# Feed-forward phase: a starting offset on the down-projection and accumulate semaphores, with the waits that use them

A Trainium2 kernel in raw Bass, reviewed for correctness before it was run.

## The reference

~~~python
import numpy as np
import jax
import jax.numpy as jnp
def _softmax(x, axis=-1):
    return jax.nn.softmax(x, axis=axis)
def _gelu(x):
    return jax.nn.gelu(x, approximate=True)
def _silu(x):
    return jax.nn.silu(x)
def _sigmoid(x):
    return jax.nn.sigmoid(x)
def _layernorm(x, axis=-1, eps=1e-05):
    m = jnp.mean(x, axis=axis, keepdims=True)
    v = jnp.var(x, axis=axis, keepdims=True)
    return (x - m) / jnp.sqrt(v + eps)
def _scatter_add(tgt, idx, src, axis=0):
    return tgt.at[idx].add(src)
def _segment_sum(src, seg, n):
    return jax.ops.segment_sum(src, seg, n)
kernel_name = 'mk_conv_attn_hybrid_d2_conv_nhwc1024_r4_ac42e3'
def setup_inputs(seed: int=0):
    np.random.seed(seed)
    _w = jnp.asarray
    def _rec_inputs():
        import jax
        import jax.numpy as jnp
        _gk = jax.random.key(seed)
        x = -7.109e-05 + 0.9999 * jax.random.normal(jax.random.fold_in(_gk, 1), (16, 16, 16, 256), jnp.float32)
        return x
    x = _rec_inputs()
    def _L0_conv_setup():
        import jax, jax.numpy as jnp
        import numpy as np
        import math
        B, T, IN_CH, OUT_CH, L = (16, 16, 16, 16, 256)
        MODES = 16
        HEADS = 4
        MIDCH = 32
        C_CONST = 1.0
        def timestep_embedding(t, dim):
            half = dim // 2
            freqs = jnp.exp(-math.log(10000.0) * jnp.arange(half, dtype=jnp.float32) / half)
            args = t[:, None] * freqs[None, :]
            return jnp.concatenate([jnp.sin(args), jnp.cos(args)], axis=-1)
        key = jax.random.key(seed)
        k1, k2, k3, k4 = jax.random.split(key, 4)
        scale_w = 1.0 / (IN_CH * OUT_CH)
        scale_e = 1.0 / (MIDCH * MODES)
        x = jax.random.normal(k1, (B, T, IN_CH, L), dtype=jnp.float32)
        t = jax.random.uniform(k2, (T,), dtype=jnp.float32) * 1000.0
        weights1 = scale_w * jax.random.uniform(k3, (IN_CH, OUT_CH, MODES, 2), dtype=jnp.float32)
        ke_weights = scale_e * jax.random.uniform(k4, (HEADS, MIDCH // HEADS, 2 * MODES), dtype=jnp.float32)
        ke_bias = jnp.zeros((1, 1, 2 * MODES), dtype=jnp.float32)
        return {'x': x, 't': t, 'weights1': weights1, 'ke_weights': ke_weights, 'ke_bias': ke_bias}
    _L0_conv_all = _L0_conv_setup()
    _L0_conv_in = {k: v for k, v in _L0_conv_all.items() if k in ('t', 'weights1', 'ke_weights', 'ke_bias')}
    del _L0_conv_all
    def _L1_attn_setup():
        import jax, jax.numpy as jnp
        import numpy as np
        D_MODEL = 256
        key = jax.random.key(seed)
        kx, kq, kk, kv, ko = jax.random.split(key, 5)
        s = 1.0 / np.sqrt(D_MODEL)
        return {'x': jax.random.normal(kx, (4, 1024, D_MODEL), dtype=jnp.float32), 'W_q': jax.random.normal(kq, (D_MODEL, D_MODEL), dtype=jnp.float32) * s, 'W_k': jax.random.normal(kk, (D_MODEL, D_MODEL), dtype=jnp.float32) * s, 'W_v': jax.random.normal(kv, (D_MODEL, D_MODEL), dtype=jnp.float32) * s, 'W_o': jax.random.normal(ko, (D_MODEL, D_MODEL), dtype=jnp.float32) * s}
    _L1_attn_all = _L1_attn_setup()
    _L1_attn_in = {k: v for k, v in _L1_attn_all.items() if k in ('W_q', 'W_k', 'W_v', 'W_o')}
    del _L1_attn_all
    def _L1_ffn_setup():
        import jax, jax.numpy as jnp
        import numpy as np
        B, S, D = (4, 512, 256)
        E, K = (8, 2)
        DFF = 4 * D
        key = jax.random.key(seed)
        k1, k2, k3, k4 = jax.random.split(key, 4)
        x = jax.random.normal(k1, (B, S, D), dtype=jnp.float32)
        router_w = jax.random.normal(k2, (D, E), dtype=jnp.float32) * (1.0 / np.sqrt(D))
        w_fc = jax.random.normal(k3, (E, D, DFF), dtype=jnp.float32) * (1.0 / np.sqrt(D))
        w_proj = jax.random.normal(k4, (E, DFF, D), dtype=jnp.float32) * (1.0 / np.sqrt(DFF))
        return {'x': x, 'router_w': router_w, 'w_fc': w_fc, 'w_proj': w_proj}
    _L1_ffn_all = _L1_ffn_setup()
    _L1_ffn_in = {k: v for k, v in _L1_ffn_all.items() if k in ('router_w', 'w_fc', 'w_proj')}
    del _L1_ffn_all
    return {'x': x, 'L0_conv_t': _L0_conv_in['t'], 'L0_conv_weights1': _L0_conv_in['weights1'], 'L0_conv_ke_weights': _L0_conv_in['ke_weights'], 'L0_conv_ke_bias': _L0_conv_in['ke_bias'], 'L1_attn_W_q': _L1_attn_in['W_q'], 'L1_attn_W_k': _L1_attn_in['W_k'], 'L1_attn_W_v': _L1_attn_in['W_v'], 'L1_attn_W_o': _L1_attn_in['W_o'], 'L1_ffn_router_w': _L1_ffn_in['router_w'], 'L1_ffn_w_fc': _L1_ffn_in['w_fc'], 'L1_ffn_w_proj': _L1_ffn_in['w_proj']}
def reference(x, L0_conv_t, L0_conv_weights1, L0_conv_ke_weights, L0_conv_ke_bias, L1_attn_W_q, L1_attn_W_k, L1_attn_W_v, L1_attn_W_o, L1_ffn_router_w, L1_ffn_w_fc, L1_ffn_w_proj):
    import jax
    import jax.numpy as jnp
    def _L0_conv_ref(x, t, weights1, ke_weights, ke_bias):
        import jax, jax.numpy as jnp
        import numpy as np
        import math
        B, T, IN_CH, OUT_CH, L = (16, 16, 16, 16, 256)
        MODES = 16
        HEADS = 4
        MIDCH = 32
        C_CONST = 1.0
        def timestep_embedding(t, dim):
            half = dim // 2
            freqs = jnp.exp(-math.log(10000.0) * jnp.arange(half, dtype=jnp.float32) / half)
            args = t[:, None] * freqs[None, :]
            return jnp.concatenate([jnp.sin(args), jnp.cos(args)], axis=-1)
        emb = timestep_embedding(t, MIDCH)
        thc = emb.reshape(T, HEADS, MIDCH // HEADS)
        thm = jnp.einsum('thc,hcm->thm', thc, ke_weights)
        thm = jnp.tile(thm, (1, IN_CH // HEADS, 1)) + ke_bias
        wt = thm.reshape(T, IN_CH, MODES, 2)
        w_temb = wt[..., 0] + 1j * wt[..., 1]
        w = weights1[..., 0] + 1j * weights1[..., 1]
        x_ft = jnp.fft.rfft(x, axis=-1)[..., :MODES]
        out = x_ft * w_temb[None]
        out = jnp.einsum('btix,iox->btox', out, w)
        norm = jnp.einsum('tix,iox->tox', jnp.abs(w_temb), jnp.abs(w)) + 1e-12
        norm = jax.nn.relu(norm / C_CONST - 1.0) + 1.0
        out = out / norm[None]
        nf = L // 2 + 1
        out_ft = jnp.zeros((B, T, OUT_CH, nf), dtype=out.dtype).at[..., :MODES].set(out)
        return jnp.fft.irfft(out_ft, n=L, axis=-1)
    def _L1_attn_ref(x, W_q, W_k, W_v, W_o):
        import jax, jax.numpy as jnp
        import numpy as np
        D_MODEL = 256
        B, T, D = x.shape
        q = jnp.einsum('btd,ed->bte', x, W_q)
        k = jnp.einsum('btd,ed->bte', x, W_k)
        v = jnp.einsum('btd,ed->bte', x, W_v)
        scale = 1.0 / jnp.sqrt(jnp.asarray(D, x.dtype))
        scores = jnp.einsum('bqd,bkd->bqk', q, k) * scale
        causal = jnp.tril(jnp.ones((T, T), dtype=bool))
        scores = jnp.where(causal, scores, -jnp.inf)
        att = jax.nn.softmax(scores, axis=-1)
        y = jnp.einsum('bqk,bkd->bqd', att, v)
        out = jnp.einsum('btd,ed->bte', y, W_o)
        return out
    def _L1_ffn_ref(x, router_w, w_fc, w_proj):
        import jax, jax.numpy as jnp
        import numpy as np
        B, S, D = (4, 512, 256)
        E, K = (8, 2)
        DFF = 4 * D
        b, s, d = x.shape
        flat_x = x.reshape(b * s, d)
        router_logits = flat_x @ router_w
        router_probs = jax.nn.softmax(router_logits, axis=-1)
        topk_w, topk_idx = jax.lax.top_k(router_probs, K)
        topk_w = topk_w / jnp.sum(topk_w, axis=-1, keepdims=True)
        combine = jnp.sum(jax.nn.one_hot(topk_idx, E, dtype=flat_x.dtype) * topk_w[..., None], axis=1)
        out = jnp.zeros_like(flat_x)
        for e in range(E):
            h = jax.nn.gelu(flat_x @ w_fc[e], approximate=False)
            out = out + combine[:, e:e + 1] * (h @ w_proj[e])
        return out.reshape(b, s, d)
    def _gn(v, G=32, eps=1e-05):
        B_, H_, W_, C_ = v.shape
        g = v.reshape(B_, H_, W_, G, C_ // G)
        m = jnp.mean(g, axis=(1, 2, 4), keepdims=True)
        s = jnp.var(g, axis=(1, 2, 4), keepdims=True)
        return ((g - m) / jnp.sqrt(s + eps)).reshape(v.shape)
    def _ln_c(v, eps=1e-06):
        m = jnp.mean(v, axis=-1, keepdims=True)
        s = jnp.var(v, axis=-1, keepdims=True)
        return (v - m) / jnp.sqrt(s + eps)
    def _ln_t(v, eps=1e-05):
        m = jnp.mean(v, axis=-1, keepdims=True)
        s = jnp.var(v, axis=-1, keepdims=True)
        return (v - m) / jnp.sqrt(s + eps)
    def _to_tokens(v):
        B_, H_, W_, C_ = v.shape
        return v.reshape(B_, H_ * W_, C_)
    def _from_tokens(t, like):
        return t.reshape(like.shape)
    x = x + _L0_conv_ref(_gn(x), L0_conv_t, L0_conv_weights1, L0_conv_ke_weights, L0_conv_ke_bias)
    t = _to_tokens(x)
    t = t + _L1_attn_ref(_ln_t(t), L1_attn_W_q, L1_attn_W_k, L1_attn_W_v, L1_attn_W_o)
    t = t + _L1_ffn_ref(_ln_t(t), L1_ffn_router_w, L1_ffn_w_fc, L1_ffn_w_proj)
    x = _from_tokens(t, x)
    return x
_drawn_inputs = setup_inputs
def setup_inputs(seed=0):
    import zlib
    import numpy as np
    out = dict(_drawn_inputs(seed))
    spreads = {'L0_conv_ke_bias': (0.0, 0.8)}
    factors = {'L0_conv_t': 43.902, 'L0_conv_weights1': 8.0, 'L0_conv_ke_weights': 200.0}
    for name, (base, spread) in spreads.items():
        noise = np.random.default_rng([zlib.crc32(name.encode()), seed]).standard_normal(out[name].shape)
        drawn = base * np.exp(spread * noise) if base else spread * noise
        out[name] = jnp.asarray(drawn.astype(out[name].dtype))
    for name, factor in factors.items():
        out[name] = (out[name] * factor).astype(out[name].dtype)
    return out
~~~

## The kernel before

This version passed the check below.

~~~python
from contextlib import ExitStack
import numpy as np
import concourse.bass as bass
from concourse import mybir
F32 = mybir.dt.float32
ALU = mybir.AluOpType
ACT = mybir.ActivationFunctionType
AX_X = mybir.AxisListType.X
P = 128
B, HT, WI, D = 16, 16, 16, 256
TOK = B * HT * WI
SEQ = HT * WI
NT = TOK // P
DH = D // P
MODES = 16
MC = 2 * MODES
NG = WI * MC // P
HEADS, MIDCH = 4, 32
GN_EPS, LN_EPS = 1e-5, 1e-5
E, DFF = 8, 1024
FC = DFF // P
TT = 512
NTT = TOK // TT
MASKED = -1e30
MAGIC = 1.5 * 2.0 ** 23
TWO_PI = 2.0 * np.pi
PI_LOW = 3.1415925
def two_pi_parts():
    parts, rest = [], TWO_PI
    for _ in range(3):
        step = 2.0 ** (np.floor(np.log2(rest)) - 8)
        parts.append(float(np.floor(rest / step) * step))
        rest -= parts[-1]
    return parts + [float(np.float32(rest))]
def constants():
    l = np.arange(D)
    x = np.arange(MODES)
    angle = 2 * np.pi * np.outer(l, x) / D
    dft = np.stack([np.cos(angle), -np.sin(angle)], axis=-1).reshape(D, MC)
    weight = np.where(x == 0, 1.0, 2.0)[:, None] / D
    idft = np.stack([np.cos(angle.T) * weight, -np.sin(angle.T) * weight], axis=1).reshape(MC, D)
    same_mode = np.repeat(np.repeat(np.eye(MODES), 2, 0), 2, 1)
    c, c2 = np.arange(MC)[:, None] % 2, np.arange(MC)[None, :] % 2
    sign_r = np.where((c == 1) & (c2 == 0), -1.0, 1.0)
    sign_i = np.where((c == 0) & (c2 == 1), 1.0, -1.0)
    masks = np.stack([same_mode * sign_r, same_mode * sign_i, same_mode * (c == 0)], axis=1)
    masks = np.tile(masks, (4, 1, 1))
    q, k = np.arange(P)[:, None], np.arange(P)[None, :]
    causal = np.concatenate([np.zeros((P, P)), np.where(k <= q, 0.0, MASKED)], axis=1)
    half = MIDCH // 2
    steps = -np.float32(np.log(10000.0)) * np.arange(half, dtype=np.float32) / np.float32(half)
    freqs = np.exp(steps.astype(np.float64)).astype(np.float32)
    angles = np.stack([np.tile(freqs, 2), np.repeat([1.0, 0.0], half), np.repeat([0.0, 1.0], half)], axis=1)
    f = np.float32
    return {
        "c_dft": dft.astype(f), "c_idft": idft.astype(f), "c_masks": masks.astype(f),
        "c_causal": causal.astype(f), "c_ident": np.eye(P, dtype=f),
        "c_group": np.kron(np.eye(P // 8), np.full((8, 8), 1 / 8)).astype(f),
        "c_angles": angles.astype(f),
    }
def hybrid_block(nc, x_tok_d, x_ch_d, t_d, mixr_w_d, mixi_w_d, temb_rw_d, temb_iw_d, bias_d, wq_d, wk_d, wv_d, wo_t_d,
                 router_d, w_fc_d, w_proj_d, c_dft_d, c_idft_d, c_masks_d, c_causal_d, c_ident_d, c_group_d,
                 c_angles_d, out_d):
    with ExitStack() as ctx:
        def sb(name, shape, dt=F32):
            return ctx.enter_context(nc.sbuf_tensor(name, shape, dt))
        def ps(name):
            return ctx.enter_context(nc.psum_tensor(name, [P, 512], F32))
        def sem(name):
            return ctx.enter_context(nc.semaphore(name))
        x = sb("x", [P, NT, D])
        xc = sb("xc", [P, DH, TOK])
        ident = sb("ident", [P, P])
        causal = sb("causal", [P, SEQ])
        dft = sb("dft", [P, DH, MC])
        idft = sb("idft", [MC, D])
        masks = sb("masks", [P, 3, MC])
        group = sb("group", [P, P])
        angles = sb("angles", [MIDCH, 3])
        wq, wk, wv, wo_t = (sb(n, [P, DH, D]) for n in ("wq", "wk", "wv", "wo_t"))
        router = sb("router", [P, DH, E])
        mixr_w = sb("mixr_w", [P, NG, WI, 2])
        mixi_w = sb("mixi_w", [P, NG, WI, 2])
        mix_r = sb("mix_r", [P, NG, WI, MODES, 2])
        mix_i = sb("mix_i", [P, NG, WI, MODES, 2])
        mix_abs = sb("mix_abs", [P, NG, WI, MODES, 2])
        sq = sb("sq", [P, NG * WI, 2])
        wabs = sb("wabs", [P, NG * WI])
        temb_rw = sb("temb_rw", [MIDCH, P])
        temb_iw = sb("temb_iw", [MIDCH, P])
        bias = sb("bias", [P, 2])
        t_row = sb("t_row", [MIDCH, HT])
        ang = sb("ang", [MIDCH, 4, HT])
        emb = sb("emb", [MIDCH, HT])
        temb = sb("temb", [P, 2, HT])
        tsq = sb("tsq", [P, 2, HT])
        tabs = sb("tabs", [P, HT])
        inv = sb("inv", [P, NG * HT])
        gst = sb("gst", [P, 8, 6])
        gmv = sb("gmv", [P, 8, 2])
        ggm = sb("ggm", [P, 8, 2])
        gtmp = sb("gtmp", [P, 3, 8])
        zr = sb("zr", [P, NG, B, HT])
        zi = sb("zi", [P, NG, B, HT])
        spec = sb("spec", [MC, TOK])
        qk_w = sb("qk_w", [P, DH, D])
        vo_w = sb("vo_w", [P, DH, D])
        spec_b = sb("spec_b", [MC, SEQ])
        st1, st2 = sb("st1", [P, 2, 6]), sb("st2", [P, 2, 6])
        mv1, mv2 = sb("mv1", [P, 2, 2]), sb("mv2", [P, 2, 2])
        rs1, rs2 = sb("rs1", [P, 2]), sb("rs2", [P, 2])
        xn = sb("xn", [P, 2, D])
        xn2 = sb("xn2", [P, 2, D])
        xn_t = sb("xn_t", [P, DH, SEQ])
        xn2_t = sb("xn2_t", [P, DH, SEQ])
        g_t = sb("g_t", [P, DH, SEQ])
        v_b = sb("v_b", [P, 2, D])
        s_b = sb("s_b", [P, 3 * P])
        p_b = sb("p_b", [P, 3 * P])
        p_t = sb("p_t", [P, 3 * P])
        nmax = sb("nmax", [P, 2])
        rsum = sb("rsum", [P, 2])
        rinv = sb("rinv", [P, 2])
        logits = sb("logits", [P, NT, E])
        hot = sb("hot", [P, 4, NT, E])
        top = sb("top", [P, 4, NT])
        combine = sb("combine", [P, NT, E])
        fc = sb("fc", [P, DH, DFF])
        proj = sb("proj", [P, FC, D])
        h = sb("h", [P, FC, TT])
        psT1, psT2, psG, psV, psS, psP, psO, psI = banks = [ps(n) for n in (
            "psT1", "psT2", "psG", "psV", "psS", "psP", "psO", "psI")]
        ld_emb, ld_x, ld_qkvo, ld_gn, ld_conv, ld_attn = (
            sem(n) for n in ("ld_emb", "ld_x", "ld_qkvo", "ld_gn", "ld_conv", "ld_attn"))
        ld_xc = [sem(f"ld_xc{c}") for c in range(4)]
        emb_step, emb_ready, sin_ready, temb_mm, temb_step, temb_ready = (
            sem(n) for n in ("emb_step", "emb_ready", "sin_ready", "temb_mm", "temb_step", "temb_ready"))
        mix_built, wabs_step, wabs_ready, norm_mm, inv_step, inv_ready = (
            sem(n) for n in ("mix_built", "wabs_step", "wabs_ready", "norm_mm", "inv_step", "inv_ready"))
        qkvo_mm, qkvo_ready = sem("qkvo_mm"), sem("qkvo_ready")
        gn_step, gn_stats, gn_mm, gn_done = (sem(n) for n in ("gn_step", "gn_stats", "gn_mm", "gn_done"))
        dft_mm, z_ready, mix_mm, spec_ready = (sem(n) for n in ("dft_mm", "z_ready", "mix_mm", "spec_ready"))
        spec_copied, idft_mm, x1_ready, ln1_step, xn_ready = (
            sem(n) for n in ("spec_copied", "idft_mm", "x1_ready", "ln1_step", "xn_ready"))
        t1_mm, xnt_ready, g_mm, gt_ready, v_mm, v_ready, s_mm = (
            sem(n) for n in ("t1_mm", "xnt_ready", "g_mm", "gt_ready", "v_mm", "v_ready", "s_mm"))
        s_masked, nmax_ready, probs_ready, pt_mm, pt_ready, pv_mm, rinv_ready = (
            sem(n) for n in ("s_masked", "nmax_ready", "probs_ready", "pt_mm", "pt_ready", "pv_mm", "rinv_ready"))
        x2_ready, ln2_step, xn2_ready, t2_mm, xn2t_ready, r_mm, logits_ready, xn2t_kept = (
            sem(n) for n in ("x2_ready", "ln2_step", "xn2_ready", "t2_mm", "xn2t_ready", "r_mm", "logits_ready", "xn2t_kept"))
        csel_ready, top_exp = sem("csel_ready"), sem("top_exp")
        idle = sb("idle", [P, 1])
        power, power_ready = sb("power", [P, 2, NG * WI]), sem("power_ready")
        gn_rs, rs1_ready, rs2_ready = sem("gn_rs"), sem("rs1_ready"), sem("rs2_ready")
        csel = sb("csel", [P, 4])
        rank = sb("rank", [P, NT, E])
        top_step, ld_w, up_mm, h_ready, down_mm, added, out_done = (
            sem(n) for n in ("top_step", "ld_w", "up_mm", "h_ready", "down_mm", "added", "out_done"))
        block = ctx.enter_context(nc.Block())
        @block.sync
        def _(sp):
            sp.dma_start(t_row[:, :], t_d.rearrange("(a t) -> a t", a=1).broadcast_to([MIDCH, HT])).then_inc(ld_emb, 16)
            sp.dma_start(angles[:, :], c_angles_d).then_inc(ld_emb, 16)
            sp.dma_start(temb_rw[:, :], temb_rw_d).then_inc(ld_emb, 16)
            sp.dma_start(temb_iw[:, :], temb_iw_d).then_inc(ld_emb, 16)
            sp.dma_start(bias[:, :], bias_d).then_inc(ld_emb, 16)
            sp.dma_start(group[:, :], c_group_d).then_inc(ld_gn, 16)
            for c in range(4):
                n = TOK // 4
                sp.dma_start(xc[:, :, c * n:(c + 1) * n],
                             x_ch_d.rearrange("(h p) n -> p h n", p=P)[:, :, c * n:(c + 1) * n]).then_inc(ld_xc[c], 16)
            sp.dma_start(x[:, :, :], x_tok_d.rearrange("(n p) d -> p n d", p=P)).then_inc(ld_x, 16)
            with sp.Fori(0, E) as e:
                sp.wait_ge(down_mm, e * (4 * NTT))
                sp.dma_start(fc[:, :, :], w_fc_d[bass.ds(e, 1)].rearrange("a (h p) f -> p (a h) f", p=P)).then_inc(ld_w, 16)
                sp.dma_start(proj[:, :, :], w_proj_d[bass.ds(e, 1)].rearrange("a (c p) d -> p (a c) d", p=P)).then_inc(ld_w, 16)
            sp.wait_ge(added, E * NTT * 4)
            sp.dma_start(out_d.rearrange("(n p) d -> p n d", p=P), x[:, :, :]).then_inc(out_done, 16)
            sp.wait_ge(out_done, 16)
        @block.gpsimd
        def _(pool):
            nc.gpsimd.memset(power[:, 0, :], 0.5).then_inc(power_ready, 1)
            nc.gpsimd.memset(power[:, 1, :], -0.5).then_inc(power_ready, 1)
            pool.wait_ge(power_ready, 2)
            pool.wait_ge(ld_conv, 16 * 4)
            for src, dst, m in ((mixr_w, mix_r, 0), (mixi_w, mix_i, 1)):
                for g in range(NG):
                    nc.gpsimd.tensor_tensor(
                        dst[:, g], src[:, g].unsqueeze(2).broadcast_to([P, WI, MODES, 2]),
                        masks[:, m].rearrange("p (a x c) -> p a x c", a=1, c=2).broadcast_to([P, WI, MODES, 2]),
                        ALU.mult).then_inc(mix_built, 1)
            pool.wait_ge(wabs_step, 2)
            nc.gpsimd.tensor_tensor(wabs[:, :], wabs[:, :], power[:, 0, :], ALU.pow).then_inc(wabs_ready, 1)
            pool.wait_ge(wabs_ready, 1)
            for g in range(NG):
                nc.gpsimd.tensor_tensor(
                    mix_abs[:, g], wabs[:, g * WI:(g + 1) * WI].rearrange("p (o x c) -> p o x c", x=1, c=1).broadcast_to([P, WI, MODES, 2]),
                    masks[:, 2].rearrange("p (a x c) -> p a x c", a=1, c=2).broadcast_to([P, WI, MODES, 2]),
                    ALU.mult).then_inc(mix_built, 1)
            pool.wait_ge(temb_step, 4)
            nc.gpsimd.tensor_tensor(tabs[:, :], tabs[:, :], power[:, 0, 0:HT], ALU.pow).then_inc(temb_ready, 1)
            with pool.Fori(0, 4) as c:
                pool.wait_ge(gn_step, c * 7 + 7)
                nc.gpsimd.tensor_tensor(gtmp[:, 2, :], gtmp[:, 2, :], power[:, 1, 0:8], ALU.pow).then_inc(gn_rs, 1)
            def rsqrt(b, rs, step, ready):
                pool.wait_ge(step, b * 5 + 5)
                nc.gpsimd.tensor_tensor(rs[:, :], rs[:, :], power[:, 1, 0:2], ALU.pow).then_inc(ready, 1)
            def copy_spec(b):
                pool.wait_ge(idft_mm, b)
                nc.gpsimd.tensor_copy(spec_b[:, :], spec[:, bass.ds(b * SEQ, SEQ)]).then_inc(spec_copied, 1)
            ln1, ln2 = (rs1, ln1_step, rs1_ready), (rs2, ln2_step, rs2_ready)
            pool.wait_ge(spec_ready, WI)
            nc.gpsimd.tensor_copy(spec_b[:, :], spec[:, 0:SEQ]).then_inc(spec_copied, 1)
            copy_spec(1)
            rsqrt(0, *ln1)
            copy_spec(2)
            rsqrt(1, *ln1)
            with pool.Fori(2, B - 1) as k:
                copy_spec(k + 1)
                rsqrt(k, *ln1)
                rsqrt(k - 2, *ln2)
            rsqrt(B - 1, *ln1)
            rsqrt(B - 3, *ln2)
            rsqrt(B - 2, *ln2)
            rsqrt(B - 1, *ln2)
        @block.scalar
        def _(act):
            act.dma_start(mixr_w[:, :, :, :], mixr_w_d).then_inc(ld_conv, 16)
            act.dma_start(mixi_w[:, :, :, :], mixi_w_d).then_inc(ld_conv, 16)
            act.dma_start(masks[:, :, :], c_masks_d).then_inc(ld_conv, 16)
            act.dma_start(dft[:, :, :], c_dft_d.rearrange("(h p) m -> p h m", p=P)).then_inc(ld_conv, 16)
            for dst, src in ((wq, wq_d), (wk, wk_d), (wv, wv_d), (wo_t, wo_t_d)):
                act.dma_start(dst[:, :, :], src.rearrange("(h p) d -> p h d", p=P)).then_inc(ld_qkvo, 16)
            act.dma_start(ident[:, :], c_ident_d).then_inc(ld_attn, 16)
            act.dma_start(idft[:, :], c_idft_d).then_inc(ld_attn, 16)
            act.dma_start(causal[:, :], c_causal_d).then_inc(ld_attn, 16)
            act.dma_start(router[:, :, :], router_d.rearrange("(h p) e -> p h e", p=P)).then_inc(ld_attn, 16)
            act.wait_ge(emb_ready, 1)
            nc.scalar.activation(emb[:, :], ang[:, 0, :], ACT.Sin).then_inc(sin_ready, 1)
            for w, bank in ((qk_w, psG), (vo_w, psV)):
                act.wait_ge(qkvo_mm, 1 if w is qk_w else 2)
                nc.scalar.activation(w[:, :, :], bank[:, :], ACT.Copy).then_inc(qkvo_ready, 1)
            def front(b):
                act.wait_ge(t1_mm, b + 1)
                if not isinstance(b, int) or b > 0:
                    act.wait_ge(s_mm, b)
                nc.scalar.activation(xn_t[:, :, :], psT1[:, :], ACT.Copy).then_inc(xnt_ready, 1)
                act.wait_ge(g_mm, b + 1)
                nc.scalar.activation(g_t[:, :, :], psG[:, :], ACT.Copy, scale=float(D) ** -0.5).then_inc(gt_ready, 1)
            def values(b):
                act.wait_ge(v_mm, b + 1)
                if not isinstance(b, int) or b > 0:
                    act.wait_ge(pv_mm, b)
                nc.scalar.activation(v_b[:, :, :], psV[:, :], ACT.Copy).then_inc(v_ready, 1)
            def softmax(b):
                act.wait_ge(nmax_ready, b + 1)
                if not isinstance(b, int) or b > 0:
                    act.wait_ge(pt_mm, b)
                    act.wait_ge(rinv_ready, b)
                nc.scalar.activation(p_b[:, 0:P], s_b[:, 0:P], ACT.Exp, bias=nmax[:, 0:1],
                                     accum_out=rsum[:, 0:1]).then_inc(probs_ready, 1)
                nc.scalar.activation(p_b[:, P:3 * P], s_b[:, P:3 * P], ACT.Exp, bias=nmax[:, 1:2],
                                     accum_out=rsum[:, 1:2]).then_inc(probs_ready, 1)
            front(0)
            values(0)
            softmax(0)
            with act.Fori(1, B) as b:
                front(b)
                values(b)
                softmax(b)
            act.wait_ge(top_step, 13)
            nc.scalar.activation(top[:, 3, :], top[:, 2, :], ACT.Exp).then_inc(top_exp, 1)
            with act.Fori(0, E * NTT) as n:
                for f in range(FC):
                    act.wait_ge(up_mm, n * FC + f + 1)
                    if f == 0:
                        act.wait_ge(down_mm, n * 4)
                    nc.scalar.activation(h[:, f, :], banks[f % 4][:, :], ACT.Gelu).then_inc(h_ready, 1)
        @block.vector
        def _(dve):
            steps = [0]
            def link(ins):
                steps[0] += 1
                ins.then_inc(emb_step, 1)
                dve.wait_ge(emb_step, steps[0])
            v = nc.vector
            def alone(s, value):
                dve.wait_ge(s, value)
                v.memset(idle[:, :], 0.0)
            dve.wait_ge(ld_emb, 16 * 5)
            a, turns, near = ang[:, 0, :], ang[:, 1, :], ang[:, 2, :]
            link(v.tensor_scalar(a, t_row[:, :], angles[:, 0:1], None, ALU.mult))
            link(v.tensor_scalar(turns, a, 1 / TWO_PI, MAGIC, ALU.mult, ALU.add))
            link(v.tensor_scalar(turns, turns, MAGIC, None, ALU.subtract))
            for part in two_pi_parts():
                link(v.scalar_tensor_tensor(a, turns, -part, a, ALU.mult, ALU.add))
            link(v.tensor_scalar(a, a, PI_LOW, -PI_LOW, ALU.min, ALU.max))
            link(v.scalar_tensor_tensor(near, a, -1.0, a, ALU.mult, ALU.min))
            link(v.tensor_scalar(near, near, np.pi / 2, angles[:, 2:3], ALU.add, ALU.mult))
            v.scalar_tensor_tensor(a, a, angles[:, 1:2], near, ALU.mult, ALU.add).then_inc(emb_ready, 1)
            dve.wait_ge(ld_conv, 16 * 4)
            flat = mixr_w[:, :, :, :].rearrange("p g o c -> p (g o) c")
            v.tensor_tensor(sq[:, :, :], flat, flat, ALU.mult).then_inc(wabs_step, 1)
            dve.wait_ge(wabs_step, 1)
            v.tensor_tensor(wabs[:, :], sq[:, :, 0], sq[:, :, 1], ALU.add).then_inc(wabs_step, 1)
            dve.wait_ge(temb_mm, 1)
            for c in range(2):
                v.tensor_scalar(temb[:, c, :], psT1[:, c * HT:(c + 1) * HT], bias[:, c:c + 1], None,
                                ALU.add).then_inc(temb_step, 1)
            dve.wait_ge(temb_step, 2)
            v.tensor_tensor(tsq[:, :, :], temb[:, :, :], temb[:, :, :], ALU.mult).then_inc(temb_step, 1)
            dve.wait_ge(temb_step, 3)
            v.tensor_tensor(tabs[:, :], tsq[:, 0, :], tsq[:, 1, :], ALU.add).then_inc(temb_step, 1)
            dve.wait_ge(norm_mm, 1)
            v.tensor_scalar(inv[:, :], psI[:, 0:NG * HT], 1e-12, 1.0, ALU.add, ALU.max).then_inc(inv_step, 1)
            dve.wait_ge(inv_step, 1)
            v.reciprocal(inv[:, :], inv[:, :]).then_inc(inv_ready, 1)
            PER = 7
            for c in range(4):
                dve.wait_ge(ld_xc[c], 16)
                tiles = [(b, hh) for b in range(4) for hh in range(DH)]
                for j, (b, hh) in enumerate(tiles):
                    ins = v.bn_stats(gst[:, j, :], xc[:, hh, c * 1024 + b * SEQ:c * 1024 + (b + 1) * SEQ])
                ins.then_inc(gn_step, 1)
                dve.wait_ge(gn_step, c * PER + 1)
                for j in range(8):
                    ins = v.bn_aggr(gmv[:, j, :], gst[:, j, :])
                ins.then_inc(gn_step, 1)
                dve.wait_ge(gn_step, c * PER + 2)
                mean, var = gmv[:, :, 0], gmv[:, :, 1]
                v.tensor_tensor(gtmp[:, 0, :], mean, mean, ALU.mult).then_inc(gn_step, 1)
                dve.wait_ge(gn_step, c * PER + 3)
                v.tensor_tensor(var, var, gtmp[:, 0, :], ALU.add).then_inc(gn_stats, 1)
                dve.wait_ge(gn_mm, c + 1)
                v.tensor_copy(ggm[:, :, :], psT2[:, 0:16]).then_inc(gn_step, 1)
                dve.wait_ge(gn_step, c * PER + 4)
                v.tensor_tensor(gtmp[:, 1, :], ggm[:, :, 0], ggm[:, :, 0], ALU.mult).then_inc(gn_step, 1)
                dve.wait_ge(gn_step, c * PER + 5)
                v.tensor_tensor(gtmp[:, 2, :], ggm[:, :, 1], gtmp[:, 1, :], ALU.subtract).then_inc(gn_step, 1)
                dve.wait_ge(gn_step, c * PER + 6)
                v.tensor_scalar(gtmp[:, 2, :], gtmp[:, 2, :], GN_EPS, None, ALU.add).then_inc(gn_step, 1)
                dve.wait_ge(gn_rs, c + 1)
                for j, (b, hh) in enumerate(tiles):
                    at = xc[:, hh, c * 1024 + b * SEQ:c * 1024 + (b + 1) * SEQ]
                    v.tensor_scalar(at, at, ggm[:, j, 0:1], gtmp[:, 2, j:j + 1], ALU.subtract,
                                    ALU.mult).then_inc(gn_done, 1)
            dve.wait_ge(temb_ready, 1)
            for g in range(NG):
                dve.wait_ge(dft_mm, g + 1)
                for z, c in ((zr, 0), (zi, 1)):
                    v.tensor_tensor(z[:, g, :, :], banks[g][:, 0:B * HT],
                                    temb[:, c:c + 1, :].broadcast_to([P, B, HT]), ALU.mult).then_inc(z_ready, 1)
            dve.wait_ge(inv_ready, 1)
            for o in range(WI):
                og, j = o // 4, o % 4
                if j == 0:
                    dve.wait_ge(mix_mm, og + 1)
                rows = slice(32 * j, 32 * j + 32)
                v.tensor_tensor(spec[:, :].rearrange("p (b t o) -> p b t o", b=B, o=WI)[:, :, :, o],
                                banks[4 + og][rows, 0:B * HT],
                                inv[rows, og * HT:(og + 1) * HT].unsqueeze(1).broadcast_to([32, B, HT]),
                                ALU.mult).then_inc(spec_ready, 1)
            def norm(b, rows, st, mv, rs, outs, step, rs_ready, ready, read, first):
                for s in range(2):
                    v.bn_stats(st[:, s, :], rows[:, s, :]).then_inc(step, 1)
                alone(step, b * 5 + 2)
                for s in range(2):
                    v.bn_aggr(mv[:, s, :], st[:, s, :]).then_inc(step, 1)
                dve.wait_ge(step, b * 5 + 4)
                v.tensor_scalar(rs[:, :], mv[:, :, 1], LN_EPS, None, ALU.add).then_inc(step, 1)
                dve.wait_ge(rs_ready, b + 1)
                if not first:
                    dve.wait_ge(read, b)
                for s in range(2):
                    v.tensor_scalar(outs[:, s, :], rows[:, s, :], mv[:, s, 0:1], rs[:, s:s + 1],
                                    ALU.subtract, ALU.mult).then_inc(ready, 1)
            def tiles_of(b):
                return x[:, bass.ds(b * 2, 2), :]
            def conv_out(b, first=False):
                dve.wait_ge(idft_mm, b + 1)
                v.tensor_tensor(tiles_of(b), psI[:, :], tiles_of(b), ALU.add).then_inc(x1_ready, 1)
                alone(x1_ready, b + 1)
                norm(b, tiles_of(b), st1, mv1, rs1, xn, ln1_step, rs1_ready, xn_ready, t1_mm, first)
            def mask_and_max(b, first=False):
                dve.wait_ge(s_mm, b + 1)
                if not first:
                    dve.wait_ge(probs_ready, b * 2)
                v.tensor_tensor(s_b[:, 0:P], psS[:, 0:P], causal[:, P:2 * P], ALU.add).then_inc(s_masked, 1)
                v.tensor_tensor(s_b[:, P:3 * P], psS[:, P:3 * P], causal[:, :], ALU.add).then_inc(s_masked, 1)
                dve.wait_ge(s_masked, b * 2 + 2)
                v.tensor_reduce(nmax[:, 0:1], s_b[:, 0:P], AX_X, ALU.max, negate=True)
                v.tensor_reduce(nmax[:, 1:2], s_b[:, P:3 * P], AX_X, ALU.max, negate=True).then_inc(nmax_ready, 1)
            def probs_out(b):
                dve.wait_ge(pt_mm, b + 1)
                v.tensor_copy(p_t[:, :], psP[:, 0:3 * P]).then_inc(pt_ready, 1)
                dve.wait_ge(probs_ready, b * 2 + 2)
                v.reciprocal(rinv[:, :], rsum[:, :]).then_inc(rinv_ready, 1)
            def attn_out(b, first=False):
                dve.wait_ge(pv_mm, b + 1)
                dve.wait_ge(rinv_ready, b + 1)
                rows = tiles_of(b)
                for s in range(2):
                    v.scalar_tensor_tensor(rows[:, s, :], psO[:, s * D:(s + 1) * D], rinv[:, s:s + 1], rows[:, s, :],
                                           ALU.mult, ALU.add).then_inc(x2_ready, 1)
                alone(x2_ready, b * 2 + 2)
                norm(b, rows, st2, mv2, rs2, xn2, ln2_step, rs2_ready, xn2_ready, t2_mm, first)
            def router_in(b, first=False):
                dve.wait_ge(t2_mm, b + 1)
                if not first:
                    dve.wait_ge(r_mm, b)
                v.tensor_copy(xn2_t[:, :, :], psT2[:, :]).then_inc(xn2t_ready, 1)
                dve.wait_ge(xn2t_ready, b + 1)
                v.tensor_copy(xc[:, :, bass.ds(b * SEQ, SEQ)], xn2_t[:, :, :]).then_inc(xn2t_kept, 1)
            def logits_out(b):
                dve.wait_ge(r_mm, b + 1)
                v.tensor_copy(logits[:, bass.ds(b * 2, 2), :], psT2[:, 0:2 * E]).then_inc(logits_ready, 1)
            dve.wait_ge(ld_x, 16)
            dve.wait_ge(ld_attn, 16 * 4)
            conv_out(0, True)
            conv_out(1)
            mask_and_max(0, True)
            probs_out(0)
            conv_out(2)
            attn_out(0, True)
            mask_and_max(1)
            router_in(0, True)
            logits_out(0)
            probs_out(1)
            conv_out(3)
            attn_out(1)
            mask_and_max(2)
            with dve.Fori(3, B - 1) as k:
                router_in(k - 2)
                logits_out(k - 2)
                probs_out(k - 1)
                conv_out(k + 1)
                attn_out(k - 1)
                mask_and_max(k)
            router_in(B - 3)
            logits_out(B - 3)
            probs_out(B - 2)
            attn_out(B - 2)
            mask_and_max(B - 1)
            router_in(B - 2)
            logits_out(B - 2)
            probs_out(B - 1)
            attn_out(B - 1)
            router_in(B - 1)
            logits_out(B - 1)
            stp = [0]
            def then(ins):
                stp[0] += 1
                ins.then_inc(top_step, 1)
                dve.wait_ge(top_step, stp[0])
            dve.wait_ge(logits_ready, B)
            for e in range(E):
                ins = v.memset(rank[:, :, e], float(E - e))
            then(ins)
            def wide(a):
                return a.unsqueeze(2).broadcast_to([P, NT, E])
            l1 = logits[:, :, :]
            for n in range(2):
                best, key, one, cand = top[:, n, :], top[:, 2, :], hot[:, n], hot[:, 2]
                then(v.tensor_reduce(best, l1, AX_X, ALU.max))
                then(v.tensor_tensor(cand, l1, wide(best), ALU.is_equal))
                then(v.tensor_tensor(cand, cand, rank[:, :, :], ALU.mult))
                then(v.tensor_reduce(key, cand, AX_X, ALU.max))
                then(v.tensor_tensor(one, cand, wide(key), ALU.is_equal))
                if n == 0:
                    then(v.scalar_tensor_tensor(hot[:, 3], one, -3e38, l1, ALU.mult, ALU.add))
                    l1 = hot[:, 3]
            then(v.tensor_tensor(top[:, 2, :], top[:, 1, :], top[:, 0, :], ALU.subtract))
            dve.wait_ge(top_exp, 1)
            then(v.tensor_scalar(top[:, 0, :], top[:, 3, :], 1.0, None, ALU.add))
            then(v.reciprocal(top[:, 0, :], top[:, 0, :]))
            then(v.tensor_tensor(top[:, 1, :], top[:, 3, :], top[:, 0, :], ALU.mult))
            then(v.tensor_tensor(hot[:, 0], hot[:, 0], wide(top[:, 0, :]), ALU.mult))
            then(v.tensor_tensor(hot[:, 1], hot[:, 1], wide(top[:, 1, :]), ALU.mult))
            then(v.tensor_tensor(combine[:, :, :], hot[:, 0], hot[:, 1], ALU.add))
            with dve.Fori(0, E) as e:
                with dve.Fori(0, NTT) as m:
                    for s in range(4):
                        dve.wait_ge(down_mm, (e * NTT + m) * 4 + s + 1)
                        row = x[:, bass.ds(m * 4 + s, 1), :].rearrange("p a d -> p (a d)")
                        v.tensor_copy(csel[:, s:s + 1], combine[:, bass.ds(m * 4 + s, 1), bass.ds(e, 1)].rearrange("p a d -> p (a d)")).then_inc(csel_ready, 1)
                        dve.wait_ge(csel_ready, (e * NTT + m) * 4 + s + 1)
                        v.scalar_tensor_tensor(row, banks[4 + s][:, 0:D], csel[:, s:s + 1], row, ALU.mult, ALU.add).then_inc(added, 1)
        @block.tensor
        def _(pe):
            mm = nc.tensor.matmul
            pe.wait_ge(ld_qkvo, 16 * 4)
            for w, m, bank in ((wq, wk, psG), (wv, wo_t, psV)):
                for a in range(DH):
                    for e in range(DH):
                        ins = mm(bank[:, a * D:(a + 1) * D], w[:, e, a * P:(a + 1) * P], m[:, e, :],
                                 start=(e == 0), stop=(e == DH - 1))
                ins.then_inc(qkvo_mm, 1)
            pe.wait_ge(ld_emb, 16 * 5)
            pe.wait_ge(sin_ready, 1)
            mm(psT1[:, 0:HT], temb_rw[:, :], emb[:, :], start=True, stop=True)
            mm(psT1[:, HT:2 * HT], temb_iw[:, :], emb[:, :], start=True, stop=True).then_inc(temb_mm, 1)
            pe.wait_ge(mix_built, 3 * NG)
            pe.wait_ge(temb_ready, 1)
            for og in range(NG):
                for g in range(NG):
                    ins = mm(psI[:, og * HT:(og + 1) * HT],
                             mix_abs[:, g, og * 4:(og + 1) * 4].rearrange("p o x c -> p (o x c)"), tabs[:, :],
                             start=(g == 0), stop=(g == NG - 1))
            ins.then_inc(norm_mm, 1)
            pe.wait_ge(ld_gn, 16)
            with pe.Fori(0, 4) as c:
                pe.wait_ge(gn_stats, c + 1)
                mm(psT2[:, 0:16], group[:, :], gmv[:, :, :], start=True, stop=True).then_inc(gn_mm, 1)
            pe.wait_ge(ld_conv, 16 * 4)
            pe.wait_ge(gn_done, NT)
            pe.wait_ge(qkvo_ready, 2)
            for g in range(NG):
                for j in range(4):
                    for hh in range(DH):
                        ins = mm(banks[g][32 * j:32 * j + 32, 0:B * HT], dft[:, hh, :],
                                 xc[:, hh, :].rearrange("p (n i) -> p i n", i=WI)[:, 4 * g + j, :],
                                 start=(hh == 0), stop=(hh == DH - 1))
                ins.then_inc(dft_mm, 1)
            pe.wait_ge(inv_ready, 1)
            for og in range(NG):
                for g in range(NG):
                    for n, (w, z) in enumerate(((mix_r, zr), (mix_i, zi))):
                        if og == 0:
                            pe.wait_ge(z_ready, 2 * g + n + 1)
                        ins = mm(banks[4 + og][:, 0:B * HT],
                                 w[:, g, og * 4:(og + 1) * 4].rearrange("p o x c -> p (o x c)"),
                                 z[:, g].rearrange("p b t -> p (b t)"), start=(g == 0 and n == 0),
                                 stop=(g == NG - 1 and n == 1))
                ins.then_inc(mix_mm, 1)
            pe.wait_ge(ld_attn, 16 * 4)
            def idft_of(b, first=False):
                pe.wait_ge(spec_copied, b + 1)
                if not first:
                    pe.wait_ge(x1_ready, b)
                for s in range(2):
                    ins = mm(psI[:, s * D:(s + 1) * D], spec_b[:, s * P:(s + 1) * P], idft[:, :], start=True, stop=True)
                ins.then_inc(idft_mm, 1)
            def transposes(b, rows, bank, ready, done, bank_read, first=False):
                pe.wait_ge(ready, b * 2 + 2)
                if not first:
                    pe.wait_ge(bank_read, b)
                for hh in range(DH):
                    for s in range(2):
                        ins = nc.tensor.transpose(bank[:, hh * SEQ + s * P:hh * SEQ + (s + 1) * P],
                                                  rows[:, s, hh * P:(hh + 1) * P], ident[:, :])
                ins.then_inc(done, 1)
            def project(b, first=False):
                pe.wait_ge(xnt_ready, b + 1)
                if not first:
                    pe.wait_ge(gt_ready, b)
                for a in range(DH):
                    for hh in range(DH):
                        ins = mm(psG[:, a * SEQ:(a + 1) * SEQ], qk_w[:, hh, a * P:(a + 1) * P], xn_t[:, hh, :],
                                 start=(hh == 0), stop=(hh == DH - 1))
                ins.then_inc(g_mm, 1)
                if not first:
                    pe.wait_ge(v_ready, b)
                for s in range(2):
                    for hh in range(DH):
                        ins = mm(psV[:, s * D:(s + 1) * D], xn_t[:, hh, s * P:(s + 1) * P], vo_w[:, hh, :],
                                 start=(hh == 0), stop=(hh == DH - 1))
                ins.then_inc(v_mm, 1)
            def route(b, first=False):
                pe.wait_ge(xn2t_ready, b + 1)
                for s in range(2):
                    for hh in range(DH):
                        ins = mm(psT2[:, s * E:(s + 1) * E], xn2_t[:, hh, s * P:(s + 1) * P],
                                 router[:, hh, :], start=(hh == 0), stop=(hh == DH - 1))
                ins.then_inc(r_mm, 1)
            def scores(b, first=False):
                pe.wait_ge(gt_ready, b + 1)
                if not first:
                    pe.wait_ge(s_masked, b * 2)
                for s in range(2):
                    for hh in range(DH):
                        ins = mm(psS[:, s * P:(2 * s + 1) * P], g_t[:, hh, s * P:(s + 1) * P],
                                 xn_t[:, hh, 0:(s + 1) * P], start=(hh == 0), stop=(hh == DH - 1))
                ins.then_inc(s_mm, 1)
            def probs_t(b, first=False):
                pe.wait_ge(probs_ready, b * 2 + 2)
                if not first:
                    pe.wait_ge(pt_ready, b)
                for n in range(3):
                    ins = nc.tensor.transpose(psP[:, n * P:(n + 1) * P], p_b[:, n * P:(n + 1) * P], ident[:, :])
                ins.then_inc(pt_mm, 1)
            def attend(b, first=False):
                pe.wait_ge(pt_ready, b + 1)
                pe.wait_ge(v_ready, b + 1)
                if not first:
                    pe.wait_ge(x2_ready, b * 2)
                mm(psO[:, 0:D], p_t[:, 0:P], v_b[:, 0, :], start=True, stop=True)
                mm(psO[:, D:2 * D], p_t[:, P:2 * P], v_b[:, 0, :], start=True, stop=False)
                mm(psO[:, D:2 * D], p_t[:, 2 * P:3 * P], v_b[:, 1, :], start=False, stop=True).then_inc(pv_mm, 1)
            t1 = (xn, psT1, xn_ready, t1_mm, xnt_ready)
            t2 = (xn2, psT2, xn2_ready, t2_mm, logits_ready)
            idft_of(0, True)
            transposes(0, *t1, True)
            project(0, True)
            idft_of(1)
            scores(0, True)
            transposes(1, *t1)
            project(1)
            probs_t(0, True)
            idft_of(2)
            attend(0, True)
            scores(1)
            transposes(2, *t1)
            transposes(0, *t2, True)
            project(2)
            route(0, True)
            probs_t(1)
            idft_of(3)
            attend(1)
            scores(2)
            with pe.Fori(3, B - 1) as k:
                transposes(k, *t1)
                transposes(k - 2, *t2)
                project(k)
                route(k - 2)
                probs_t(k - 1)
                idft_of(k + 1)
                attend(k - 1)
                scores(k)
            transposes(B - 1, *t1)
            transposes(B - 3, *t2)
            project(B - 1)
            route(B - 3)
            probs_t(B - 2)
            attend(B - 2)
            scores(B - 1)
            transposes(B - 2, *t2)
            route(B - 2)
            probs_t(B - 1)
            attend(B - 1)
            transposes(B - 1, *t2)
            route(B - 1)
            pe.wait_ge(logits_ready, B)
            pe.wait_ge(x2_ready, 2 * B)
            pe.wait_ge(xn2t_kept, B)
            with pe.Fori(0, E) as e:
                with pe.Fori(0, NTT) as m:
                    pe.wait_ge(ld_w, e * 32 + 32)
                    for f in range(FC):
                        if f >= 4:
                            pe.wait_ge(h_ready, (e * NTT + m) * FC + f - 3)
                        for hh in range(DH):
                            ins = mm(banks[f % 4][:, :], fc[:, hh, f * P:(f + 1) * P], xc[:, hh, bass.ds(m * TT, TT)],
                                     start=(hh == 0), stop=(hh == DH - 1))
                        ins.then_inc(up_mm, 1)
                    pe.wait_ge(h_ready, (e * NTT + m) * FC + FC)
                    for s in range(4):
                        pe.wait_ge(added, (e * NTT + m) * 4)
                        for f in range(FC):
                            ins = mm(banks[4 + s][:, 0:D], h[:, f, s * P:(s + 1) * P], proj[:, f, :],
                                     start=(f == 0), stop=(f == FC - 1))
                        ins.then_inc(down_mm, 1)
def laid_out(i):
    f = {n: np.asarray(a) for n, a in i.items()}
    flat = f["x"].reshape(TOK, D)
    w = f["L0_conv_weights1"]
    swapped = w[..., ::-1]
    mixr = np.stack([w, swapped], axis=3)
    mixi = np.stack([swapped, w], axis=3)
    def rows(a):
        return np.ascontiguousarray(a.transpose(0, 2, 3, 1, 4).reshape(NG, P, WI, 2).transpose(1, 0, 2, 3))
    ke = f["L0_conv_ke_weights"]
    temb_w = []
    for c in range(2):
        full = np.zeros((HEADS, MIDCH // HEADS, HEADS, MODES, 2), ke.dtype)
        for hd in range(HEADS):
            full[hd, :, hd] = ke[hd, :, c::2, None]
        temb_w.append(full.reshape(MIDCH, P))
    kb = f["L0_conv_ke_bias"].reshape(MODES, 2)
    bias = np.broadcast_to(kb[None, :, None, :], (4, MODES, 2, 2)).reshape(P, 2)
    return {
        "x_tok": flat, "x_ch": flat.T, "t": f["L0_conv_t"], "mixr_w": rows(mixr), "mixi_w": rows(mixi),
        "temb_rw": temb_w[0], "temb_iw": temb_w[1], "bias": bias, "wq": f["L1_attn_W_q"], "wk": f["L1_attn_W_k"],
        "wv": f["L1_attn_W_v"], "wo_t": f["L1_attn_W_o"].T, "router": f["L1_ffn_router_w"],
        "w_fc": f["L1_ffn_w_fc"], "w_proj": f["L1_ffn_w_proj"],
    }
def kernel(**inputs):
    import concourse.bacc as bacc
    from concourse.bass_utils import run_bass_kernel_spmd
    nc = bacc.Bacc("TRN2", target_bir_lowering=False, num_devices=1)
    arrays, args = {}, []
    for name, a in {**laid_out(inputs), **constants()}.items():
        a = np.ascontiguousarray(a)
        arrays["in_" + name] = a
        args.append(nc.dram_tensor("in_" + name, a.shape, mybir.dt.from_np(a.dtype), kind="ExternalInput").ap())
    args.append(nc.dram_tensor("out", (TOK, D), F32, kind="ExternalOutput").ap())
    hybrid_block(nc, *args)
    r = run_bass_kernel_spmd(nc, [arrays], core_ids=[0])
    return r.results[0]["out"].reshape(B, HT, WI, D)
~~~

## The change

The expert feed-forward loop now counts `down_mm` and `added` from one instead of zero. The tensor engine posts one opening increment on each semaphore as its first two instructions. Every wait on those semaphores in the sync, scalar, vector and tensor programs is raised by one. Waits that were trivially true on the first trip now wait for a real credit, and the order of weight loads, GELU, down-projection and accumulation is kept.

~~~diff
--- before.py
+++ after.py
@@ -170,12 +170,12 @@
                 sp.dma_start(xc[:, :, c * n:(c + 1) * n],
                              x_ch_d.rearrange("(h p) n -> p h n", p=P)[:, :, c * n:(c + 1) * n]).then_inc(ld_xc[c], 16)
             sp.dma_start(x[:, :, :], x_tok_d.rearrange("(n p) d -> p n d", p=P)).then_inc(ld_x, 16)
             with sp.Fori(0, E) as e:
-                sp.wait_ge(down_mm, e * (4 * NTT))
+                sp.wait_ge(down_mm, e * (4 * NTT) + 1)
                 sp.dma_start(fc[:, :, :], w_fc_d[bass.ds(e, 1)].rearrange("a (h p) f -> p (a h) f", p=P)).then_inc(ld_w, 16)
                 sp.dma_start(proj[:, :, :], w_proj_d[bass.ds(e, 1)].rearrange("a (c p) d -> p (a c) d", p=P)).then_inc(ld_w, 16)
-            sp.wait_ge(added, E * NTT * 4)
+            sp.wait_ge(added, E * NTT * 4 + 1)
             sp.dma_start(out_d.rearrange("(n p) d -> p n d", p=P), x[:, :, :]).then_inc(out_done, 16)
             sp.wait_ge(out_done, 16)
         @block.gpsimd
         def _(pool):
@@ -273,9 +273,9 @@
             with act.Fori(0, E * NTT) as n:
                 for f in range(FC):
                     act.wait_ge(up_mm, n * FC + f + 1)
                     if f == 0:
-                        act.wait_ge(down_mm, n * 4)
+                        act.wait_ge(down_mm, n * 4 + 1)
                     nc.scalar.activation(h[:, f, :], banks[f % 4][:, :], ACT.Gelu).then_inc(h_ready, 1)
         @block.vector
         def _(dve):
             steps = [0]
@@ -479,16 +479,18 @@
             then(v.tensor_tensor(combine[:, :, :], hot[:, 0], hot[:, 1], ALU.add))
             with dve.Fori(0, E) as e:
                 with dve.Fori(0, NTT) as m:
                     for s in range(4):
-                        dve.wait_ge(down_mm, (e * NTT + m) * 4 + s + 1)
+                        dve.wait_ge(down_mm, (e * NTT + m) * 4 + s + 2)
                         row = x[:, bass.ds(m * 4 + s, 1), :].rearrange("p a d -> p (a d)")
                         v.tensor_copy(csel[:, s:s + 1], combine[:, bass.ds(m * 4 + s, 1), bass.ds(e, 1)].rearrange("p a d -> p (a d)")).then_inc(csel_ready, 1)
                         dve.wait_ge(csel_ready, (e * NTT + m) * 4 + s + 1)
                         v.scalar_tensor_tensor(row, banks[4 + s][:, 0:D], csel[:, s:s + 1], row, ALU.mult, ALU.add).then_inc(added, 1)
         @block.tensor
         def _(pe):
             mm = nc.tensor.matmul
+            pe.sem_inc(down_mm, 1)
+            pe.sem_inc(added, 1)
             pe.wait_ge(ld_qkvo, 16 * 4)
             for w, m, bank in ((wq, wk, psG), (wv, wo_t, psV)):
                 for a in range(DH):
                     for e in range(DH):
@@ -653,9 +655,9 @@
                                      start=(hh == 0), stop=(hh == DH - 1))
                         ins.then_inc(up_mm, 1)
                     pe.wait_ge(h_ready, (e * NTT + m) * FC + FC)
                     for s in range(4):
-                        pe.wait_ge(added, (e * NTT + m) * 4)
+                        pe.wait_ge(added, (e * NTT + m) * 4 + 1)
                         for f in range(FC):
                             ins = mm(banks[4 + s][:, 0:D], h[:, f, s * P:(s + 1) * P], proj[:, f, :],
                                      start=(f == 0), stop=(f == FC - 1))
                         ins.then_inc(down_mm, 1)
~~~

## The check

The check is the build for the chip, then a run in the instruction-level simulator with its race detector on. The run must end, and the outputs must be finite and agree with the reference within bounds. The ways it can end:

A. it passes
B. a data race: two accesses to the same memory (SBUF, PSUM or DRAM) that nothing orders, a PSUM bank conflict among them
C. a semaphore race: a wait that different increments can meet, or an increment or clear that is not ordered with a wait and can change what the wait sees
D. deadlock or hang: instructions wait on each other for ever, whether the build finds the cycle, the simulator stops, or the run times out
E. NaN or inf turns up in an output or on the way
F. wrong values: finite, but they differ from the reference by more than the check allows
G. a read of memory that was never written or still holds another tile's data, or an access out of bounds
H. the build refuses the kernel: no space, an operand or instruction that the hardware rules do not allow, or a check of the builder such as low-precision accumulation
I. the chip stops the program with an error

## The review, before the run

Only `down_mm` and `added` change, so the work is to find every increment and wait on them and to ask whether the new increments are ordered with the old ones.

**Completeness of the shift.** `down_mm` is waited on in three programs:
- SP: `e * (4 * NTT) + 1`
- ACT: `n * 4 + 1`
- DVE: `(e * NTT + m) * 4 + s + 2`

`added` is waited on by PE, `(e * NTT + m) * 4 + 1`, and by SP, `E * NTT * 4 + 1`. No other wait names either semaphore, and each was raised by exactly one. The extra supply is `pe.sem_inc(down_mm, 1)` and `pe.sem_inc(added, 1)`, outside any loop, so each runs once.

**Totals.** NTT is 4096/512 = 8 and E is 8. PE posts 8·8·4 = 256 down-projection increments plus one, giving 257. DVE's last wait is (7·8+7)·4+3+2 = 257. DVE posts 256 on `added` plus PE's one, giving 257, and SP's last wait is 257. `up_mm` already counts to 512, so the values are not unusual.

**First trip, for a cycle.** The two increments come before PE's first wait, `pe.wait_ge(ld_qkvo, 16 * 4)`, so nothing blocks them. SP at e=0 needs `down_mm` ≥ 1 and gets it, then loads `fc` and `proj`. PE waits `ld_w` ≥ 32 and runs the up matmuls. ACT at n=0 needs `down_mm` ≥ 1, which holds. PE needs `added` ≥ 1, its own early increment. DVE at s=0 needs 2, which takes one completed down group. No cycle.

**Two incrementers on `added`.** This is new: PE and DVE both raise it. DVE's first increment follows `down_mm` ≥ 2, which needs a down matmul issued after PE passed `added` ≥ 1. So PE's increment always precedes every DVE increment. At PE's trip t the wait is 4t+1: one from PE plus all 4t from earlier trips. At s=0 DVE's next increment needs a down group that lies behind that wait; at s=1 to 3 PE has already passed a wait for the same value. No other set of increments can meet it. SP's 257 needs all of them.

**Two kinds of increment on `down_mm`.** The sequencer's increment and the matmul increments are both PE's. The Trainium skill's PSUM page warns that a sequencer increment says nothing about earlier engine work. Here none precedes it, and it stands for no data. Down matmuls are issued thousands of instructions later, after PE has itself waited for `added` ≥ 1.

**Reuse of buffers.**
- `fc` and `proj`: expert e is loaded after 32e down groups plus the credit, so all reads by the previous expert are complete.
- `h`: ACT's wait at f=0 requires all 4n earlier groups. Exact, since the next group needs this trip's `h_ready`.
- Banks 4 to 7: PE's wait requires all earlier DVE accumulations before the next trip overwrites them.
- Banks 0 to 3: `h_ready` guards f ≥ 4. The next trip's first four follow the full `h_ready` wait. Unchanged.
- DVE's read of bank 4+s: value t·4+s+2 means s+1 groups of this trip are complete.
- `csel`: its own semaphore is unchanged. Column s is rewritten only after that trip's later `down_mm`, which follows `added` for the previous use.
- `x` to DRAM: SP waits for all 256 accumulations.

**Initial state.** Other engines also increment semaphores in their first instructions of the same block (SP's loads, Pool's memsets). An early increment on PE needs no guarantee that they lacked.

**Shapes, dtypes, numerics, uninitialised reads.** No operand, tile or arithmetic instruction changed.

**Least trust.** `pe.sem_inc(added, 1)` beside DVE's `.then_inc(added, 1)`: a detector that simply objects to two engines raising one semaphore would flag it. By happens-before it is ordered. A smaller doubt is whether the builder accepts a bare `sem_inc` on the tensor engine.

Chances: A 87%, B 2%, C 6%, D 1.5%, E 0.3%, F 0.7%, G 0.3%, H 2%, I 0.2%.

Forecast: A

## The result

The version passed the check.

## Which parts matter

Each of these was run through the same check:

- the change without its part at lines 174 to 177 (from `sp.wait_ge(down_mm, e * (4 * NTT))`) of the kernel before: failed with a data race ("RaceCondition: Single-core race (core 0) / WRITE(proj) without proper synchronization with prior op READ(proj) which is PE instruction #983, but this WRITE is only synchronized with PE instructions through #982. The current op is SDMA packets on HWDGE queue of SP (qSPDynamicHW) engines 0,1,2,3,4,5,6,7,8,9,10,11,12,13,14,15 (#14 on engine 0). / Prior Instruction I-1472 :  PE Matmult wait:S[added]>=R[PE_tmp_1442] out=[dt.float32@psI_set:[[512, 128], [1, 256]]] in=[dt.float32@proj_set:[[2048, 128], [1, 256]], dt.float32@h_set+384:[[4096, 128], [1, 128]]] st")
- the change without its part at lines 277 to 277 (from `act.wait_ge(down_mm, n * 4)`) of the kernel before: passed the check
- the change without its part at lines 483 to 483 (from `dve.wait_ge(down_mm, (e * NTT + m) * 4 + s + 1)`) of the kernel before: failed with a data race ("PsumBankConflict: PSUM bank conflict (core 0): PE WRITE(psS) and the earlier DVE READ(psS) both use PSUM bank 4, partitions 0-31, and nothing orders them: the earlier instruction is DVE instruction #671 and engine PE is only synchronized with DVE instructions through #663. Two engines may not access one 2048-byte PSUM bank within the same 32-partition quadrant at the same time, reads included and whether or not their bytes overlap (here partitions 0-127 on DVE and 0-127 on PE): the bank is one single-ported RAM per partition and the hardware does not arb")

## Why

The offset works because one credit on each semaphore is matched by one more on every wait that has to count completed groups or accumulations. The credits are `pe.sem_inc(down_mm, 1)` and `pe.sem_inc(added, 1)`, ahead of PE's first wait, so they depend on nothing. After them, `down_mm` equals one plus the completed down groups, and `added` equals one plus the completed accumulations.

**Weights (SP).** `sp.wait_ge(down_mm, e * (4 * NTT) + 1)` needs 33 at e=1, which is the credit plus all 32 groups of expert 0. With this part left out the wait is 32, so 31 groups suffice. That run failed with a write of `proj` against PE instruction #983, with PE known only through #982.

Counting matmuls and transposes fits this exactly. There are 94 before the attention pipeline and 16·32 = 512 in it, so expert 0 starts at #607. Each trip has 16 up and 32 down matmuls, so m=7 starts at #943 and its four groups start at #959, #967, #975 and #983. #983 is the first matmul of s=3, which agrees with `psI` and `h_set+384` in the message. The part also holds SP's last wait, on `added`, but the reported failure concerns only `proj`. Whether dropping that +1 alone would fail is not run.

**Banks 4 to 7, read side (DVE).** `dve.wait_ge(down_mm, (e * NTT + m) * 4 + s + 2)` needs the credit plus s+1 groups of this trip. With `+ 1`, the first trip's wait at s=0 is met by the credit alone, so nothing holds DVE's read of bank 4 until the group is written.

That run reported the conflict on `psS`, between DVE #671 and a PE write, with PE synchronized only through DVE #663. Through `top_step` and `h_ready`, PE knows DVE up to the subtraction that makes `top_step` 13. Six table operations, one `tensor_copy` into `csel` and one `scalar_tensor_tensor` follow it: eight instructions, so #671 is the first accumulation. PE's `added` wait could not order that pair, because at trip 0 its own credit meets it.

**Banks 4 to 7, write side (PE).** `pe.wait_ge(added, (e * NTT + m) * 4 + 1)` needs the credit plus all accumulations of earlier trips. Without the +1, one accumulation, the read of bank 7, could still be open. Not run.

**`h` (ACT).** Leaving out the +1 on `act.wait_ge(down_mm, n * 4 + 1)` passed. By count, that wait then admits one unfinished group. The wait before it, `act.wait_ge(up_mm, n * FC + f + 1)`, already closes the gap. The first up tile of trip n follows every down group of trip n-1 in PE's program, and the Trainium skill's PSUM page says matmuls complete in program order. The `down_mm` wait is therefore redundant in either form, and its +1 only keeps the counting uniform.

**Two incrementers on `added`.** PE's credit precedes every DVE increment. DVE needs `down_mm` ≥ 2, hence a down matmul issued after PE passed `added` ≥ 1. The passing run shows the detector accepted this.

**The credits themselves.** Removing them was not run. By the code it would deadlock. Without the first, SP waits for `down_mm` ≥ 1 before loading weights that PE's earlier `ld_w` wait needs. Without the second, PE waits for `added` ≥ 1 before the first down group, which DVE needs before it can add.

## On a chip

The pass does not show that both semaphores stand at zero when PE's two opening increments land on a chip; nothing shown supports or denies it. The increments carry no completion meaning, so the Trainium skill's warning in "PSUM — Partial Sum Buffer" about sequencer increments overtaking engine work does not bite here; that rests on the skill page and on their place before all PE work.

## The review in hindsight

The forecast was right. The deciding step was listing every wait on the two semaphores and finding each raised by one against one credit, then closing the first-trip cycle: "The two increments come before PE's first wait". The happens-before argument for two engines on `added` also held, and it was the place named as least trusted.

Two statements were loose. "`h`: ACT's wait at f=0 requires all 4n earlier groups. Exact" counts correctly, but it presents that wait as the guard. The run with ACT's +1 removed passed, and the `up_mm` wait just above it shows why: it already implies the earlier down groups.

"Down matmuls are issued thousands of instructions later" was not counted. 622 matmuls and transposes come before the first down matmul. The conclusion did not depend on the number.

## What to carry to other kernels

When a semaphore gets an opening credit, list every wait on it in every engine's program: a wait left at its old value is met one event early. Here that was a race at the SP and DVE waits. For each such wait, ask whether another wait on the same path already implies the order. ACT's `up_mm` wait did, so the run without that +1 still passed this check. Check also that each credit is posted ahead of any wait that depends on it.
